# A change to a kernel

A Trainium2 kernel in raw Bass. Each change is traced through the code before it is run; then its result is given, and at the end why.

## The inputs

From the reference program:

~~~python
kernel_name = 'mk_gnn_preln_d1_gnn_r64_40eea1'
~~~

The reference program's inputs, by name, type and shape:

~~~text
x: float32 [100000, 128]
src: int32 [25000]
dst: int32 [25000]
edge_attr_64: float32 [25000, 64]
L0_gnn_msg_w1: float32 [192, 128]
L0_gnn_msg_b1: float32 [128]
L0_gnn_msg_w2: float32 [128, 128]
L0_gnn_msg_b2: float32 [128]
L0_gnn_upd_w1: float32 [256, 128]
L0_gnn_upd_b1: float32 [128]
L0_gnn_upd_w2: float32 [128, 128]
L0_gnn_upd_b2: float32 [128]
~~~

## The kernel

This version passes the check below. Parts that the changes do not touch are left out, as marked.

~~~python
import concourse.bass as bass
from concourse import mybir
from concourse.alu_op_type import AluOpType as ALU
from contextlib import ExitStack
def bass_preln_gnn(
    nc: bass.Bass,
    x: bass.AP,
    src: bass.AP,
    dst: bass.AP,
    edge_attr: bass.AP,
    msg_w1: bass.AP,
    msg_b1: bass.AP,
    msg_w2: bass.AP,
    msg_b2: bass.AP,
    upd_w1: bass.AP,
    upd_b1: bass.AP,
    upd_w2: bass.AP,
    upd_b2: bass.AP,
    out: bass.AP,
):
    f32 = mybir.dt.float32
    bf16 = mybir.dt.bfloat16
    i32 = mybir.dt.int32
    ACT = mybir.ActivationFunctionType
    AX = mybir.AxisListType
    NODES, D = x.shape
    EDGES, DE = edge_attr.shape
    EPS = 1e-5
    P = 128
    T = 16
    GN = P * T
    C = 4
    GE = P * C
    Q = T // 4
    G = -(-NODES // GN)
    LAST = G - 1
    R = 4
    QV = 2
    TV = 9
    AHEAD = 2
    assert 2 * DE == P and C == 4 and T == 16 and 8 < TV < 12
    assert G == -(-EDGES // GE) and LAST % R == 0
    NODE_LAST = NODES - GN
    EDGE_LAST = EDGES - GE
    CARRY_LAST = EDGE_LAST - 1 - (LAST - 1) * GE
    FAR = 1 << 20
    SQD = float(D) ** 0.5
    NT = T + 2 * C
    NB = 65
    FIRST = 2 * AHEAD * C
    STEPS = 8 + 2 + 4 * 4
    LN = 12
    NE = 6
    SB = 10
    SW = EDGES // SB
    HALVES = (SW // 2, SW // 4, SW // 20, SW // 100, SW // 500, 1)
    FLAT = 4 * SW + (4 + SB) * GE + 2
    assert SW * SB == EDGES
    ctx = ExitStack()
    with ctx:
        def sb(name, shape, dt=f32):
            return ctx.enter_context(nc.sbuf_tensor(name, shape, dt))
        def ps(name):
            return ctx.enter_context(nc.psum_tensor(name, [P, 512], f32))
        def sem(name):
            return ctx.enter_context(nc.semaphore(name))
        mask_dram = nc.dram_tensor("mask_dram", [G, GE], bf16, kind="Internal").ap()
        src_sorted = nc.dram_tensor("src_sorted", [EDGES, 1], i32, kind="Internal").ap()
        dst_sorted = nc.dram_tensor("dst_sorted", [EDGES, 1], i32, kind="Internal").ap()
        erow_dram = nc.dram_tensor("erow_dram", [G * GE, D], f32, kind="Internal").ap()
        attr_sorted = nc.dram_tensor("attr_sorted", [EDGES, DE], f32, kind="Internal").ap()
# ... lines 72 to 86 left out
        xin = [sb(f"xin{s}", [P, T, D]) for s in range(R)]
        y = [sb(f"y{s}", [P, T, D]) for s in range(2)]
        hT = [sb(f"hT{s}", [D, 512]) for s in range(2)]
        uT = [sb(f"uT{q}", [D, 4, P]) for q in range(Q)]
# ... lines 91 to 107 left out
        DEXT = FLAT - GE - 2
        dext = flat[0:G, DEXT:DEXT + GE + 2].bitcast(i32)
        d_prev, d_cur, d_next = dext[:, 0:GE], dext[:, 1:GE + 1], dext[:, 2:GE + 2]
        srow = ueT[0:G, :, :].rearrange("g c p -> g (c p)").bitcast(i32)
        gidx = sb("gidx", [G, 1], i32)
        bound = sb("bound", [G, 1])
        lastg = sb("lastg", [G, 1])
# ... lines 115 to 118 left out
        bad_sum = sb("bad_sum", [G, 2])
        mrow = sb("mrow", [G, GE], bf16)
        in_idx, out_idx = sb("in_idx", [P, G, 2, C], i32), sb("out_idx", [P, G, C], i32)
        starts = sb("starts", [P, G, C])
        first_idx = sb("first_idx", [P, 2, AHEAD, C], i32)
        row_idx = sb("row_idx", [P, G, C], i32)
        o_idx = sb("o_idx", [P, C], i32)
        rank_col, src_col, dst_col = (o_idx[0:G, n:n + 1] for n in range(3))
        skip = sb("skip", [P, 1])
# ... lines 128 to 130 left out
        bO = [ps("bO0"), ps("bO1")]
        bM, bE = ps("bM"), ps("bE")
        late_ps = bE[:, C * G:C * G + 1]
        s_x = [sem(f"s_x{s}") for s in range(R)]
        s_ea = [sem(f"s_ea{s}") for s in range(2)]
        s_mask = [sem(f"s_mask{s}") for s in range(2)]
        s_src = [sem(f"s_src{s}") for s in range(R)]
# ... lines 138 to 143 left out
        s_idc, s_bad = sem("s_idc"), sem("s_bad")
        s_sorted_keys = sem("s_sorted_keys")
        s_flag_ps, s_flag = sem("s_flag_ps"), sem("s_flag")
        s_mrow, s_idf, s_idx_ps, s_idx = sem("s_mrow"), sem("s_idf"), sem("s_idx_ps"), sem("s_idx")
# ... lines 148 to 154 left out
        v_seed, a_seed = sem("v_seed"), sem("a_seed")
        s_c2 = sem("s_c2")
        p_hT, p_ea, p_hs, p_hd = sem("p_hT"), sem("p_ea"), sem("p_hs"), sem("p_hd")
        p_pre, p_z, p_m, p_out, p_oute = (sem(n) for n in ("p_pre", "p_z", "p_m", "p_out", "p_oute"))
        a_hT, a_ea, a_hs, a_hd, a_u, a_z, a_ue = (sem(n) for n in ("a_hT", "a_ea", "a_hs", "a_hd", "a_u", "a_z", "a_ue"))
        v_run, v_out, v_oute = sem("v_run"), sem("v_out"), sem("v_oute")
# ... lines 161 to 163 left out
        s_wv, s_xs0 = sem("s_wv"), sem("s_xs0")
        s_ends, s_ends_ps, s_starts = sem("s_ends"), sem("s_ends_ps"), sem("s_starts")
        s_firsts, s_firsts_ps = sem("s_firsts"), sem("s_firsts_ps")
        s_base, s_in_idx, s_late_ps, s_late_flag = sem("s_base"), sem("s_in_idx"), sem("s_late_ps"), sem("s_late_flag")
# ... lines 168 to 170 left out
        s_skip, s_oi = sem("s_skip"), sem("s_oi")
# ... lines 172 to 180 left out
        sf, df, wf, same_next, bad, first = (part[:, n, :] for n in range(6))
        def wait(eng, s, count):
            if not (isinstance(count, int) and count <= 0):
                eng.wait_ge(s, count)
        def filled(i, k, slots):
            return (R // slots) * i + k // slots + 1
        def landed(g):
            return 2 * C * 16 * (g // R + 1) - (C * 16 if g % R == 0 else 0)
        def node_rows(t, base):
            return t[bass.ds(base, GN), :].rearrange("(p t) d -> p t d", t=T)
        def attr_rows(t, base):
            return t[bass.ds(base, GE), :].rearrange("(c p) d -> p c d", c=C)
        def col(v):
            return v.rearrange("(n a) -> n a", a=1)
        WV_LOADS, W_LOADS = 5 * 16, 8 * 16
        c2_quad = c2_rows.rearrange("p (a d) -> p a d", a=1).to_broadcast([P, 4, D])
        def quad_of(bank):
            return bank[:, :].rearrange("p (a d) -> p a d", a=4)
        block = ctx.enter_context(nc.Block())
        @block.sync
        def _(sp):
            def load_x(base, s):
                sp.dma_start(xin[s][:, :, :], node_rows(x, base)).then_inc(s_x[s], 16)
            def load_keys(d):
                for a, b in ((1, 33), (33, LAST)):
                    mid = bass.AP(tensor=d.tensor, offset=d.offset + a * GE - 1, ap=[[GE, b - a], [1, GE + 2]])
                    sp.dma_start(dext[a:b, :], mid).then_inc(s_dext, 16)
                sp.dma_start(dext[0:1, 1:GE + 2], d[0:GE + 1].rearrange("(a n) -> a n", a=1)).then_inc(s_dext, 16)
                sp.dma_start(dext[LAST:G, 0:GE + 1], d[EDGE_LAST - 1:EDGES].rearrange("(a n) -> a n", a=1)).then_inc(s_dext, 16)
            def load_src(v):
                sp.dma_start(srow[0:LAST, :], v[0:LAST * GE].rearrange("(g n) -> g n", n=GE)).then_inc(s_srow, 16)
                sp.dma_start(srow[LAST:G, :], v[EDGE_LAST:EDGES].rearrange("(g n) -> g n", n=GE)).then_inc(s_srow, 16)
            for n, d in enumerate((src, dst)):
                sp.dma_start(raw[n * AHEAD * C:(n + 1) * AHEAD * C, :],
                             d[0:AHEAD * GE].rearrange("(m p) -> m p", p=P)).then_inc(s_raw, 16)
            sp.wait_ge(s_fill, 2)
            load_keys(dst)
            load_src(src)
            sp.wait_ge(v_init, 2)
            for t, v in ((W1b[0][0:DE, :], msg_w1[D:D + DE, :]), (W1b[1][DE:P, :], msg_w1[D:D + DE, :]), (b1[:, :], col(msg_b1))):
                sp.dma_start(t, v).then_inc(s_w, 16)
            sp.wait_ge(s_flag, 1)
            unsorted = sp.value_load(flags[0:1, 0:1])
            with sp.If(unsorted != 0):
                for b in range(SB):
                    if b:
                        sp.wait_ge(r_step[b - 1], STEPS * GE + 1)
                    sp.dma_start(dst_blk, dst[b * SW:(b + 1) * SW].partition_broadcast(G)).then_inc(r_blk, 16)
                sp.wait_ge(r_rank, 1)
                def attr_column(c):
                    rest = edge_attr[0:LAST * GE, :].rearrange("(g n) d -> g n d", n=GE)[:, c, :]
                    sp.dma_start(attr_row[0:LAST, :], rest).then_inc(r_row, 16)
                    sp.dma_start(attr_row[LAST:G, :], edge_attr[bass.ds(c + EDGE_LAST, 1), :]).then_inc(r_row, 16)
# ... lines 234 to 248 left out
            def load_mask(g, s):
                m = mask_dram[bass.ds(g, 1), :].rearrange("a n -> (a n)")
                sp.dma_start(mask[s][:, :], m.partition_broadcast(P)).then_inc(s_mask[s], 16)
            def load_attr(base, s):
                with sp.If(unsorted != 0):
                    sp.dma_start(ea[s][:, :, :], attr_rows(attr_sorted, base)).then_inc(s_ea[s], 16)
                with sp.If(unsorted == 0):
                    sp.dma_start(ea[s][:, :, :], attr_rows(edge_attr, base)).then_inc(s_ea[s], 16)
            load_attr(0, 0)
            load_x(GN, 1)
            load_attr(GE, 1)
            load_x(2 * GN, 2)
            sp.wait_ge(s_mrow, 1)
            sp.dma_start(mask_dram, mrow[:, :]).then_inc(s_mstore, 16)
            sp.wait_ge(s_mstore, 16)
            load_mask(0, 0)
            load_mask(1, 1)
            def keep_rows(g, s):
                sp.wait_ge(v_oute, g + 1)
                sp.dma_start(erow_dram[bass.ds(g * GE, GE), :].rearrange("(p c) d -> p c d", c=C),
                             xd[s][:, :, :]).then_inc(s_keep[s], 16)
            def step(i, k):
                g = R * i + k
                static = isinstance(g, int)
                if not static or g > 0:
                    keep_rows(g - 1, (k - 1) % R)
                if not static or g + 3 <= LAST:
# ... lines 276 to 278 left out
                if not static or g + 2 <= LAST:
# ... lines 280 to 282 left out
                    load_attr(EDGE_LAST if static and g + 2 == LAST else (g + 2) * GE, k % 2)
                sp.wait_ge(v_out, Q * (g + 1))
                sp.dma_start(node_rows(out, g * GN), xin[k % R][:, :, :]).then_inc(s_store[k % R], 16)
            def last_step():
                k = LAST % R
                last_before = (LAST - 1) % R
                keep_rows(LAST - 1, last_before)
                sp.wait_ge(s_store[last_before], 16 * filled(0, LAST - 1, R))
                for q in range(Q):
                    sp.wait_ge(v_out, Q * LAST + q + 1)
                    sp.dma_start(node_rows(out, NODE_LAST)[:, 4 * q:4 * q + 4, :],
                                 xin[k][:, 4 * q:4 * q + 4, :]).then_inc(s_store[k], 16)
            for k in range(R):
                step(0, k)
# ... lines 297 to 306 left out
        def _(pool):
            def carry_wait(n=0):
                pool.tensor_tensor(out=pad[:, n:n + 1], in0=ident[0:1, 0:1], in1=ident[0:1, 0:1], op=ALU.add)
            pool.memset(dext[:, 0:1], -1).then_inc(s_fill, 1)
            pool.memset(dext[:, GE + 1:GE + 2], FAR).then_inc(s_fill, 1)
            pool.iota(gidx[:, :], pattern=[[0, 1]], base=0, channel_multiplier=1).then_inc(s_iota, 1)
            pool.memset(b2[:, :], 0.0).then_inc(s_zero, 1)
            pool.memset(ident[:, :], 0.0).then_inc(s_ident, 1)
# ... lines 315 to 319 left out
            def first_gather(n, t, g, landed_sem):
                for c in range(C):
                    pool.indirect_dma_start(t[:, c, :], None, x,
                                            bass.IndirectOffsetOnAxis(first_idx[:, n, g, c:c + 1], 0)).then_inc(landed_sem, 16)
# ... lines 324 to 342 left out
                def every(v):
                    return v.to_broadcast([G, SW])
# ... lines 345 to 409 left out
            def gather(n, t, g):
                for c in range(C):
                    pool.indirect_dma_start(t[:, c, :], None, x,
                                            bass.IndirectOffsetOnAxis(in_idx[:, g, n, c:c + 1], 0)).then_inc(s_src[g % R], 16)
            def scatter(g, table):
                for c in range(C):
                    pool.indirect_dma_start(out, bass.IndirectOffsetOnAxis(table[:, g, c:c + 1], 0), xd[g % R][:, c, :], None,
                                            bounds_check=NODES - 1, oob_is_err=False).then_inc(s_scat[g % R], 16)
            pool.wait_ge(s_in_idx, 2)
            for g in range(G):
# ... lines 420 to 428 left out
                if g == 1:
                    pool.wait_ge(s_idx, 2)
                    pool.wait_ge(s_late_flag, 1)
                    late = pool.value_load(flags[0:1, 1:2])
                if g > 0:
                    pool.wait_ge(v_oute, g)
                    pool.wait_ge(s_store[(g - 1) % R], 16 * ((g - 1) // R + 1))
                    scatter(g - 1, row_idx)
            for k in range(R):
                pool.wait_ge(s_scat[k], 16 * C * (LAST // R))
            with pool.If(late != 0):
# ... lines 440 to 442 left out
                with pool.Fori(0, LAST) as g:
                    pool.tensor_copy(o_idx[:, :], out_idx[:, g, :]).then_inc(s_oi, 1)
                    pool.dma_start(xd[1][:, :, :], erow_dram[bass.ds(g * GE, GE), :].rearrange("(p c) d -> p c d", c=C)).then_inc(s_back, 16)
                    pool.wait_ge(s_back, 16 * (g + 1))
                    pool.wait_ge(s_oi, g + 1)
                    carry_wait()
                    for c in range(C):
                        pool.indirect_dma_start(out, bass.IndirectOffsetOnAxis(o_idx[:, c:c + 1], 0), xd[1][:, c, :], None,
                                                bounds_check=NODES - 1, oob_is_err=False).then_inc(s_late, 16)
                    pool.wait_ge(s_late, 16 * C * (g + 1))
                    carry_wait(1)
            pool.wait_ge(v_oute, G)
            pool.wait_ge(s_store[LAST % R], 16 * (LAST // R + Q))
            scatter(LAST, out_idx)
            pool.wait_ge(s_scat[LAST % R], 16 * C * (LAST // R + 1))
        @block.scalar
        def _(act):
            def relu_scaled(o, i):
                return nc.scalar.activation(o, i, ACT.Relu, scale=SQD)
            def norm_tiles(s, r, js, first=False):
                for j in js:
                    last = nc.scalar.activation(y[s][:, j, :], xin[r][:, j, :], ACT.Identity,
                                                scale=rstd[s][:, j:j + 1], bias=shift[s][:, j:j + 1])
                    if first and j == TV - 1:
                        last.then_inc(s_y, 1)
                    if j == 3 * T // 4 - 1:
                        last.then_inc(s_y2, 1)
                    if j == T - 1:
                        last.then_inc(s_y3, 1)
            def norm_edges(s, r, js):
                for j in js:
                    t, tile, k = (xs[r], ys, j) if j < C else (xd[r], yd, j - C)
                    last = nc.scalar.activation(tile[s][:, k, :], t[:, k, :], ACT.Identity,
                                                scale=rstd[s][:, T + j:T + j + 1], bias=shift[s][:, T + j:T + j + 1])
                    if k == C - 1:
                        last.then_inc(s_ye, 1)
            act.dma_start(xin[0][:, :, :], node_rows(x, 0)).then_inc(s_x[0], 16)
            act.wait_ge(s_zero, 1)
            for t, v in ((W2[:, :], msg_w2), (U1b[:, :], upd_w1[D:2 * D, :]), (b2[:, 0:1], col(msg_b2)), (b2[:, 32:33], col(msg_b2)),
                         (b2[:, 64:65], col(msg_b2))):
                act.dma_start(t, v).then_inc(s_wv, 16)
            for t, v in ((U1a[:, :], upd_w1[0:D, :]), (c1[:, :], col(upd_b1)), (W1a[:, :], msg_w1[0:D, :]),
                         (U2[:, :], upd_w2), (c2[:, 0:D], upd_b2.partition_broadcast(P))):
                act.dma_start(t, v).then_inc(s_w, 16)
            def root(chain, j=slice(0, NT)):
                act.wait_ge(s_ln, LN * chain + 6)
                nc.scalar.activation(st_root[:, j], st_v[:, j], ACT.Sqrt).then_inc(s_root, 1)
            act.wait_ge(s_w2t_ps, 1)
            nc.scalar.activation(W2T[:, :], bM[:, 0:D], ACT.Copy).then_inc(s_w2t, 1)
            act.wait_ge(s_v_ps, 1)
            nc.scalar.activation(V[:, :], bE[:, 0:D], ACT.Copy).then_inc(s_v, 1)
            nc.scalar.activation(c2[0:NB, D:2 * D], bE[0:NB, D:2 * D], ACT.Copy).then_inc(s_v, 1)
            act.wait_ge(s_sorted_keys, 1)
            nc.scalar.activation(sf, srow[:, :], ACT.Copy).then_inc(s_ends, 1)
            nc.scalar.activation(df, d_cur, ACT.Copy).then_inc(s_ends, 1)
            for n in range(2):
                act.wait_ge(s_ends_ps, n + 1)
                nc.scalar.activation(in_idx[:, :, n, :].rearrange("p g c -> p c g"),
                                     bO[n][:, 0:C * G].rearrange("p (c g) -> p c g", c=C), ACT.Copy).then_inc(s_in_idx, 1)
            root(0, slice(0, T + C))
            act.wait_ge(s_v, 2)
            act.wait_ge(s_w, W_LOADS)
            act.wait_ge(s_ln, LN)
            norm_edges(0, 0, range(C))
            act.wait_ge(p_hT, 1)
            relu_scaled(hT[0][:, :], bT[0][:, :]).then_inc(a_hT, 1)
            act.wait_ge(s_y, 2)
            norm_tiles(0, 0, range(T // 2, T - 4), True)
            def evac_u(g, k):
                act.wait_ge(p_pre, Q * g + k + 1)
                nc.scalar.activation(uT[k][:, :, :].rearrange("d c p -> d (c p)"), bP[0][:, :], ACT.Relu,
                                     bias=c1[:, 0:1]).then_inc(a_u, 1)
            def group(i, k):
                g, s = R * i + k, k % 2
                more = not isinstance(g, int) or g < LAST
                act.wait_ge(p_hT, Q * g + 2)
                relu_scaled(hT[1][:, :], bT[1][:, :]).then_inc(a_hT, 1)
                act.wait_ge(p_ea, g + 1)
                nc.scalar.activation(eaT[:, :], bM[:, 0:2 * P], ACT.Copy).then_inc(a_ea, 1)
                if g == 0:
                    root(1, slice(T + C, NT))
                act.wait_ge(p_hs, g + 1)
                relu_scaled(hsT[:, :], bT[0][:, :]).then_inc(a_hs, 1)
                evac_u(g, 0)
                act.wait_ge(p_hT, Q * g + 3)
                relu_scaled(hT[0][:, :], bT[1][:, :]).then_inc(a_hT, 1)
                if g == 0:
                    act.wait_ge(s_ln, 2 * LN)
                    norm_edges(0, 0, range(C, NE))
                norm_edges(s, k % R, range(NE, 2 * C))
                norm_tiles(s, k % R, range(T - 4, T - 3))
                act.wait_ge(p_z, g + 1)
                nc.scalar.activation(zT[:, :], bP[1][:, :], ACT.Relu, bias=b1[:, 0:1]).then_inc(a_z, 1)
                evac_u(g, 1)
                norm_tiles(s, k % R, range(T - 3, T - 2))
                act.wait_ge(p_hd, g + 1)
                relu_scaled(hdT[:, :], bT[0][:, :]).then_inc(a_hd, 1)
                norm_tiles(s, k % R, range(T - 2, T - 1))
                if g > 0:
                    act.wait_ge(v_out, Q * g)
                    nc.scalar.activation(quad_of(bO[1]), c2_quad, ACT.Copy).then_inc(a_seed, 1)
                if more:
                    root(g + 2)
                norm_tiles(s, k % R, range(T - 1, T))
                evac_u(g, 2)
                act.wait_ge(p_hT, Q * g + 4)
                relu_scaled(hT[1][:, :], bT[1][:, :]).then_inc(a_hT, 1)
                act.wait_ge(v_run, g + 1)
                nc.scalar.activation(ueT[:, :, :].rearrange("d c p -> d (c p)"), run[s][:, :], ACT.Relu,
                                     bias=c1[:, 0:1]).then_inc(a_ue, 1)
                if more:
                    act.wait_ge(s_ln, LN * (g + 3))
                    norm_edges(1 - s, (k + 1) % R, range(0, C))
                evac_u(g, 3)
                if more:
                    norm_edges(1 - s, (k + 1) % R, range(C, NE))
                    act.wait_ge(p_hT, Q * g + 5)
                    relu_scaled(hT[0][:, :], bT[0][:, :]).then_inc(a_hT, 1)
                    norm_tiles(1 - s, (k + 1) % R, range(TV, T - 4))
# ... lines 562 to 564 left out
        def _(dve):
# ... lines 566 to 574 left out
            def stats(r, js):
                for j in js:
                    t, k = (xin[r], j) if j < T else (xs[r], j - T) if j < T + C else (xd[r], j - T - C)
                    last = nc.vector.bn_stats(st[:, j, :], t[:, k, :])
                return last
            dve.wait_ge(s_dext, 64)
            dve.wait_ge(s_fill, 2)
            nc.vector.tensor_tensor(out=bad, in0=d_cur, in1=d_next, op=ALU.is_gt).then_inc(s_idc, 1)
            dve.wait_ge(s_idc, 1)
            nc.vector.reduce_sum(bad_sum[:, 0:1], bad, axis=AX.X).then_inc(s_bad, 1)
            dve.wait_ge(s_flag_ps, 1)
            nc.vector.tensor_copy(flags[0:1, 0:1], bE[0:1, 0:1]).then_inc(s_flag, 1)
            V_ = nc.vector
            dve.wait_ge(s_iota, 1)
            V_.tensor_scalar(base_row[:, :], gidx[:, :], float(GE), float(EDGE_LAST), ALU.mult, ALU.min).then_inc(s_base, 1)
            def ln_variance(chain, s, j=slice(0, NT)):
                n = LN * chain
                dve.wait_ge(s_tiles_stats, 2 * chain if chain else 1)
                V_.tensor_tensor(out=st_dif[:, j], in0=st[:, j, 1], in1=st[:, j, 4], op=ALU.subtract).then_inc(s_ln, 1)
                V_.scalar_tensor_tensor(out=st_q[:, j], in0=st[:, j, 2], scalar=float(D) * EPS, in1=st[:, j, 5],
                                        op0=ALU.add, op1=ALU.add).then_inc(s_ln, 1)
                V_.tensor_tensor(out=st_sum[:, j], in0=st[:, j, 1], in1=st[:, j, 4], op=ALU.add).then_inc(s_ln, 1)
                dve.wait_ge(s_ln, n + 1)
                V_.tensor_tensor(out=st_dd[:, j], in0=st_dif[:, j], in1=st_dif[:, j], op=ALU.mult).then_inc(s_ln, 1)
                dve.wait_ge(s_ln, n + 3)
                V_.tensor_scalar(mean[s][:, j], st_sum[:, j], 0.5, None, ALU.mult).then_inc(s_ln, 1)
                dve.wait_ge(s_ln, n + 4)
                V_.scalar_tensor_tensor(out=st_v[:, j], in0=st_dd[:, j], scalar=float(D) / 4, in1=st_q[:, j],
                                        op0=ALU.mult, op1=ALU.add).then_inc(s_ln, 1)
            def ln_inverse(chain, j=slice(0, NT)):
                dve.wait_ge(s_root, chain + 1)
                V_.reciprocal(st_r[:, j], st_root[:, j]).then_inc(s_ln, 1)
            def ln_newton1(chain, j=slice(0, NT)):
                dve.wait_ge(s_ln, LN * chain + 7)
                V_.scalar_tensor_tensor(out=st_dd[:, j], in0=st_r[:, j], scalar=-0.5, in1=st_r[:, j],
                                        op0=ALU.mult, op1=ALU.mult).then_inc(s_ln, 1)
            def ln_newton2(chain, j=slice(0, NT)):
                dve.wait_ge(s_ln, LN * chain + 8)
                V_.tensor_tensor(out=st_q[:, j], in0=st_dd[:, j], in1=st_v[:, j], op=ALU.mult).then_inc(s_ln, 1)
            def ln_rstd(chain, s, j=slice(0, NT), steps=1):
                dve.wait_ge(s_ln, LN * chain + 9)
                V_.scalar_tensor_tensor(out=rstd[s][:, j], in0=st_q[:, j], scalar=1.5, in1=st_r[:, j],
                                        op0=ALU.add, op1=ALU.mult).then_inc(s_ln, steps)
            def ln_starts(chain, s, g):
                dve.wait_ge(s_ln, LN * chain + 10)
                o = rstd[s][:, T + C:NT]
                V_.tensor_tensor(out=o, in0=o, in1=starts[:, g, :] if isinstance(g, int) else
                                 starts[:, bass.ds(g, 1), :].rearrange("p a c -> p (a c)"), op=ALU.mult).then_inc(s_ln, 1)
            def ln_shift(chain, s, j=slice(0, NT)):
                dve.wait_ge(s_ln, LN * chain + 11)
                V_.scalar_tensor_tensor(out=shift[s][:, j], in0=mean[s][:, j], scalar=-1.0, in1=rstd[s][:, j],
                                        op0=ALU.mult, op1=ALU.mult).then_inc(s_ln, 1)
            def seed(g, q):
                dve.wait_ge(v_out, Q * g + q - 1)
                V_.tensor_copy(quad_of(bO[q % 2]), c2_quad).then_inc(v_seed, 1)
            def norm_tile(s, r, k):
                return V_.tensor_scalar(y[s][:, k, :], xin[r][:, k, :], mean[s][:, k:k + 1], rstd[s][:, k:k + 1],
                                        ALU.subtract, ALU.mult)
            def norm(g, r, q, start=None):
                s = r % 2
                start = 4 * q if start is None else start
                for k in range(start, min(4 * q + 4, TV)):
                    last = norm_tile(s, r, k)
                last.then_inc(s_y, 1)
            dve.wait_ge(s_x[0], 16)
            stats(0, range(T))
            dve.wait_ge(s_sorted_keys, 1)
            V_.tensor_tensor(out=first, in0=d_cur, in1=d_prev, op=ALU.not_equal).then_inc(s_firsts, 1)
            dve.wait_ge(s_gathered, 1)
            dve.wait_ge(s_xs0, C * 16)
            stats(0, range(T, T + C)).then_inc(s_tiles_stats, 1)
            src_tiles = slice(0, T + C)
            ln_variance(0, 0, src_tiles)
            ln_inverse(0, src_tiles)
            ln_newton1(0, src_tiles)
            ln_newton2(0, src_tiles)
            ln_rstd(0, 0, src_tiles, 2)
            ln_shift(0, 0, src_tiles)
            dve.wait_ge(s_ln, LN - 1)
            norm(0, 0, 0)
            norm(0, 0, 1)
            V_.tensor_tensor(out=mrow[:, :], in0=d_cur, in1=d_prev, op=ALU.is_equal).then_inc(s_mrow, 1)
            dve.wait_ge(s_firsts_ps, 1)
            V_.tensor_copy(starts[:, :, :].rearrange("p g c -> p c g"),
                           bE[:, 0:C * G].rearrange("p (c g) -> p c g", c=C)).then_inc(s_starts, 1)
            dve.wait_ge(s_src[0], landed(0))
            dst_tiles = slice(T + C, NT)
            stats(0, range(T + C, NT)).then_inc(s_tiles_stats, 1)
            ln_variance(1, 0, dst_tiles)
            ln_inverse(1, dst_tiles)
            ln_newton1(1, dst_tiles)
            ln_newton2(1, dst_tiles)
            ln_rstd(1, 0, dst_tiles)
            dve.wait_ge(s_starts, 1)
            ln_starts(1, 0, 0)
            ln_shift(1, 0, dst_tiles)
# ... lines 671 to 675 left out
            dve.wait_ge(s_c2, 2)
            V_.tensor_copy(c2_mid[:, :], c2_rest[:, :]).then_inc(s_c2, 1)
            dve.wait_ge(s_c2, 3)
            V_.tensor_tensor(out=c2_rest2[:, :], in0=c2_rest[:, :], in1=c2_mid[:, :], op=ALU.subtract).then_inc(s_c2, 1)
            dve.wait_ge(v_init, 4)
            V_.tensor_copy(bias_parts[0:1, :], c2_hi[0:1, :]).then_inc(s_c2, 1)
            V_.tensor_copy(bias_parts[32:33, :], c2_mid[32:33, :]).then_inc(s_c2, 1)
            dve.wait_ge(s_c2, 4)
            V_.tensor_copy(bias_parts[64:65, :], c2_rest2[64:65, :]).then_inc(s_c2, 1)
            def end_rows():
                V_.tensor_tensor(out=same_next, in0=d_cur, in1=d_next, op=ALU.is_equal).then_inc(s_idc, 1)
                V_.tensor_scalar(bound[:, :], gidx[:, :], float(GN), float(GN), ALU.mult, ALU.add).then_inc(s_idc, 1)
                V_.tensor_scalar(lastg[:, :], gidx[:, :], float(LAST), float(FAR), ALU.is_equal, ALU.mult).then_inc(s_idc, 1)
                dve.wait_ge(s_idc, 4)
                V_.tensor_scalar(bound[:, :], bound[:, :], float(NODE_LAST), lastg[:, 0:1], ALU.min, ALU.add).then_inc(s_idc, 1)
                dve.wait_ge(s_ends, 2)
                V_.scalar_tensor_tensor(out=wf, in0=same_next, scalar=float(FAR), in1=df,
                                        op0=ALU.mult, op1=ALU.add).then_inc(s_idf, 1)
                dve.wait_ge(s_idc, 5)
                V_.tensor_scalar(bad, df, bound[:, 0:1], None, ALU.is_ge).then_inc(s_idc, 1)
                dve.wait_ge(s_idc, 6)
                V_.reduce_sum(bad_sum[:, 1:2], bad, axis=AX.X).then_inc(s_bad, 1)
            def scatter_tables():
                dve.wait_ge(s_idx_ps, 1)
                V_.tensor_copy(out_idx[:, :, :].rearrange("p g c -> p c g"),
                               bE[:, 0:C * G].rearrange("p (c g) -> p c g", c=C)).then_inc(s_idx, 1)
                dve.wait_ge(s_late_ps, 1)
                V_.tensor_copy(flags[0:1, 1:2], late_ps[0:1, :]).then_inc(s_late_flag, 1)
                V_.tensor_scalar(skip[:, :], late_ps, 1.0, float(FAR), ALU.min, ALU.mult).then_inc(s_skip, 1)
                dve.wait_ge(s_skip, 1)
                V_.tensor_scalar(row_idx[:, :, :].rearrange("p g c -> p c g"),
                                 bE[:, 0:C * G].rearrange("p (c g) -> p c g", c=C), skip[:, 0:1], None, ALU.add).then_inc(s_idx, 1)
            def add_out(g, r, q):
                dve.wait_ge(p_out, Q * g + q + 1)
                if q >= 2:
                    dve.wait_ge((s_y2, s_y3)[q - 2], g + 1)
                o = xin[r][:, 4 * q:4 * q + 4, :].rearrange("p t d -> p (t d)")
                V_.tensor_tensor(out=o, in0=bO[q % 2][:, :], in1=o, op=ALU.add).then_inc(v_out, 1)
            def group(i, k):
                g, s = R * i + k, k % 2
                more = not isinstance(g, int) or g < LAST
                if more:
                    nxt = (k + 1) % R
                    dve.wait_ge(s_x[nxt], 16 * filled(i, k + 1, R))
                    dve.wait_ge(s_ln, LN * (g + 2))
                    stats(nxt, range(T)).then_inc(s_tiles_stats, 1)
                    dve.wait_ge(s_src[nxt], landed(g + 1))
                    stats(nxt, range(T, NT)).then_inc(s_tiles_stats, 1)
                    wait(dve, s_ye, 2 * g)
                    wait(dve, s_y, (Q - 1) * g)
                    wait(dve, s_y3, g)
                add_out(g, k % R, 0)
                if more:
                    ln_variance(g + 2, 1 - s)
                seed(g, 2)
                dve.wait_ge(p_m, g + 1)
                wait(dve, v_run, g)
                wait(dve, a_ue, g)
                dve.wait_ge(s_mask[s], 16 * filled(i, k, 2))
                last_col = CARRY_LAST if isinstance(g, int) and g == LAST else GE - 1
                V_.tensor_tensor_scan(run[s][:, :], mask[s][:, :], bM[:, :], run[1 - s][:, last_col:last_col + 1],
                                      ALU.mult, ALU.add).then_inc(v_run, 1)
                if more:
                    ln_inverse(g + 2)
                if more:
                    ln_newton1(g + 2)
                    ln_newton2(g + 2)
                if more:
                    ln_rstd(g + 2, 1 - s)
                    wait(dve, p_hT, Q * g)
                    dve.wait_ge(s_ln, LN * (g + 3) - 2)
                    norm_tile(1 - s, (k + 1) % R, 0)
                    ln_starts(g + 2, 1 - s, g + 1)
                    norm_tile(1 - s, (k + 1) % R, 1)
                    ln_shift(g + 2, 1 - s)
                    norm(g + 1, (k + 1) % R, 0, 2)
                add_out(g, k % R, 1)
                seed(g, 3)
                if g == 0:
                    end_rows()
                if g == 1:
                    scatter_tables()
                if more:
                    norm(g + 1, (k + 1) % R, 1)
                    norm(g + 1, (k + 1) % R, 2)
                add_out(g, k % R, 2)
                if not more:
                    add_out(g, k % R, 3)
                dve.wait_ge(p_oute, g + 1)
                o = xd[k % R][:, :, :]
                V_.tensor_tensor(out=o, in0=bE[:, :].rearrange("p (c d) -> p c d", c=C), in1=o, op=ALU.add).then_inc(v_oute, 1)
                if more:
                    add_out(g, k % R, 3)
                    seed(g, 4)
            dve.wait_ge(v_init, 5)
            for g in range(G):
                group(g // R, g % R)
        @block.tensor
        def _(pe):
            mm = nc.tensor.matmul
            pe.wait_ge(s_ident, 3)
            pe.wait_ge(s_rawf, 1)
            nc.tensor.transpose(bT[1][:, 0:FIRST], rawf, ident[0:FIRST, 0:FIRST]).then_inc(s_first_ps, 1)
            pe.wait_ge(s_bad, 1)
            mm(bE[0:1, 0:1], bad_sum[:, 0:1], ones[0:G, 0:1], start=True, stop=True).then_inc(s_flag_ps, 1)
            pe.wait_ge(s_wv, WV_LOADS)
            nc.tensor.transpose(bM[:, 0:D], W2[:, :], ident[:, :]).then_inc(s_w2t_ps, 1)
            pe.wait_ge(s_w2t, 1)
            pe.wait_ge(s_flag, 1)
            mm(bE[:, 0:D], W2T[:, :], U1b[:, :], start=True, stop=True)
            mm(bE[0:NB, D:2 * D], b2[:, :], U1b[:, :], start=True, stop=True).then_inc(s_v_ps, 1)
            def index_columns(t, bank):
                for c in range(C):
                    last = nc.tensor.transpose(bank[:, c * G:(c + 1) * G], t[:, c * P:(c + 1) * P], ident[0:G, 0:G])
                return last
            def transposed(bank, tiles):
                for k, t in enumerate(tiles):
                    last = nc.tensor.transpose(bank[:, k * P:(k + 1) * P], t, ident[:, :])
                return last
            def quarter(s, q):
                return [y[s][:, k, :] for k in range(4 * q, 4 * q + 4)]
            def update(g, k, h):
                pe.wait_ge(a_hT, Q * g + k + 1)
                mm(bP[0][:, :], U1a[:, :], h[:, :], start=True, stop=True).then_inc(p_pre, 1)
            def bias(bank, g):
                if isinstance(g, int) and g == 0:
                    pe.wait_ge(s_c2, 7)
                    pe.wait_ge(v_init, 3)
                mm(bank[:, :].rearrange("p (a d) -> p a d", a=4), ones_b[:, 0:P],
                   c2_parts.rearrange("n (a d) -> n a d", a=1).to_broadcast([P, 4, D]), start=True, stop=False)
            def output(bank, u, seeded=True):
                for c in range(4):
                    last = mm(bank[:, c * D:(c + 1) * D], u[:, c, :], U2[:, :], start=False, stop=c == 3, skip_group_check=seeded)
                return last
            pe.wait_ge(s_ends, 1)
            index_columns(sf, bO[0]).then_inc(s_ends_ps, 1)
            pe.wait_ge(s_ends, 2)
            index_columns(df, bO[1]).then_inc(s_ends_ps, 1)
            pe.wait_ge(s_v, 2)
            pe.wait_ge(s_firsts, 1)
            index_columns(first, bE).then_inc(s_firsts_ps, 1)
            pe.wait_ge(s_y, 1)
            transposed(bT[0], quarter(0, 0)).then_inc(p_hT, 1)
# ... lines 819 to 821 left out
            def group(i, k):
                g, s = R * i + k, k % 2
                more = not isinstance(g, int) or g < LAST
                pe.wait_ge(s_y, (Q - 1) * g + 2)
                wait(pe, a_hT, Q * g)
                transposed(bT[1], quarter(s, 1)).then_inc(p_hT, 1)
                pe.wait_ge(s_ea[s], 16 * filled(i, k, 2))
                wait(pe, v_run, g)
                transposed(bM, [ea[s][:, c:c + 2, :].rearrange("p c d -> p (c d)") for c in range(0, C, 2)]).then_inc(p_ea, 1)
                wait(pe, a_u, Q * g)
                update(g, 0, hT[0])
                pe.wait_ge(s_ye, 2 * g + 1)
# ... lines 834 to 839 left out
                pe.wait_ge(a_ea, g + 1)
                wait(pe, a_z, g)
                for h in range(2):
                    mm(bP[1][:, :].rearrange("d (j h p) -> d j h p", j=2, h=2)[:, :, h, :], W1b[h][:, :],
                       eaT[:, :].rearrange("d (j p) -> d j p", j=2), start=h == 0, stop=False)
                pe.wait_ge(a_hs, g + 1)
                mm(bP[1][:, :], W1a[:, :], hsT[:, :], start=False, stop=True).then_inc(p_z, 1)
                pe.wait_ge(a_u, Q * g + 1)
                update(g, 1, hT[1])
                pe.wait_ge(s_ye, 2 * g + 2)
                transposed(bT[0], [yd[s][:, c, :] for c in range(C)]).then_inc(p_hd, 1)
                if g == 0:
                    bias(bO[0], g)
                    bias(bO[1], g)
                wait(pe, v_seed, 3 * g)
                output(bO[0], uT[0], g > 0).then_inc(p_out, 1)
                if isinstance(g, int) and g == 0:
                    pe.wait_ge(s_c2, 7)
                mm(bM[:, :], vb_parts, ones_b[:, :], start=True, stop=False)
                pe.wait_ge(a_z, g + 1)
                mm(bM[:, :], V[:, :], zT[:, :], start=False, stop=False)
                pe.wait_ge(a_hd, g + 1)
                mm(bM[:, :], U1a[:, :], hdT[:, :], start=False, stop=True).then_inc(p_m, 1)
                pe.wait_ge(a_u, Q * g + 2)
                update(g, 2, hT[0])
                if g == 1:
                    pe.wait_ge(v_oute, 1)
                    pe.wait_ge(s_idf, 1)
                    index_columns(wf, bE).then_inc(s_idx_ps, 1)
                    pe.wait_ge(s_bad, 2)
                    mm(late_ps, ones[0:G, :], bad_sum[:, 1:2], start=True, stop=True).then_inc(s_late_ps, 1)
                pe.wait_ge(s_y3, g + 1)
                transposed(bT[1], quarter(s, 3)).then_inc(p_hT, 1)
                wait(pe, a_seed, g)
                output(bO[1], uT[1], g > 0).then_inc(p_out, 1)
                pe.wait_ge(v_seed, 3 * g + 1)
                pe.wait_ge(a_u, Q * g + 3)
                update(g, 3, hT[1])
                output(bO[0], uT[2]).then_inc(p_out, 1)
                if more:
                    pe.wait_ge(s_y, (Q - 1) * g + 4)
                    transposed(bT[0], quarter(1 - s, 0)).then_inc(p_hT, 1)
                def update_edges():
                    wait(pe, v_oute, g)
                    if g == 0:
                        pe.wait_ge(s_starts, 1)
                    if g == 1:
                        pe.wait_ge(s_idx, 2)
                        pe.wait_ge(s_late_flag, 1)
                    bias(bE, g)
                    pe.wait_ge(a_ue, g + 1)
                    output(bE, ueT, False).then_inc(p_oute, 1)
                if more:
                    update_edges()
                pe.wait_ge(v_seed, 3 * g + 2)
                pe.wait_ge(a_u, Q * g + 4)
                output(bO[1], uT[3]).then_inc(p_out, 1)
                if not more:
                    update_edges()
            for g in range(G):
                group(g // R, g % R)
_INS = ['x', 'src', 'dst', 'edge_attr_64', 'L0_gnn_msg_w1', 'L0_gnn_msg_b1', 'L0_gnn_msg_w2', 'L0_gnn_msg_b2',
        'L0_gnn_upd_w1', 'L0_gnn_upd_b1', 'L0_gnn_upd_w2', 'L0_gnn_upd_b2']
def kernel(**inputs):
    import numpy as _np
    import concourse.bacc as _bacc
# ... lines 906 to 909 left out
    for name in _INS:
        a = _np.ascontiguousarray(inputs[name])
        arrays[f"in_{name}_dram"] = a
        args.append(nc.dram_tensor(f"in_{name}_dram", a.shape, _mybir.dt.from_np(a.dtype), kind="ExternalInput").ap())
    x = arrays["in_x_dram"]
    args.append(nc.dram_tensor("out_dram", x.shape, _mybir.dt.from_np(x.dtype), kind="ExternalOutput").ap())
# ... lines 916 to 919 left out
~~~

## The check

Each version is built for the chip and then run in the instruction-level simulator with its race detector on. The run must end, and the outputs must be finite and agree with the reference within bounds. A version can fail by a data race, a semaphore race, a deadlock, NaN or inf, wrong values, a read of memory that it has not written, or a refusal by the build. The simulator fills memory that was never written with NaN and refuses most reads of bytes that still belong to an earlier tile. The race detector takes semaphore waits and drains, with what follows from them, as order. Queue order serves between TensorE's matmuls and transposes, except in the row-tile case below; on another engine it does not order a compute instruction's write after an earlier compute instruction's read, whatever the distance. It also counts as data races, when nothing orders them, two engines on one PSUM bank and 32-partition quadrant, reads included; two matmuls from different row tiles of one tiling mode into one bank and quadrant; and two Pool instructions in which different Q7 cores both read or both write the same 16 partitions, the cores being counted from each operand's start partition. A wait on an engine's compute instruction covers its earlier compute instructions. Most reads of SBUF or PSUM bytes last written under another tensor's name are refused, padding included.

## Change 1, to the kernel above

~~~diff
--- before.py
+++ after.py
@@ -215,6 +215,7 @@
                              d[0:AHEAD * GE].rearrange("(m p) -> m p", p=P)).then_inc(s_raw, 16)
             sp.wait_ge(s_fill, 2)
             load_keys(dst)
+            load_x(0, 0)
             load_src(src)
             sp.wait_ge(v_init, 2)
             for t, v in ((W1b[0][0:DE, :], msg_w1[D:D + DE, :]), (W1b[1][DE:P, :], msg_w1[D:D + DE, :]), (b1[:, :], col(msg_b1))):
@@ -255,14 +256,16 @@
                 with sp.If(unsorted == 0):
                     sp.dma_start(ea[s][:, :, :], attr_rows(edge_attr, base)).then_inc(s_ea[s], 16)
             load_attr(0, 0)
-            load_x(GN, 1)
             load_attr(GE, 1)
-            load_x(2 * GN, 2)
             sp.wait_ge(s_mrow, 1)
             sp.dma_start(mask_dram, mrow[:, :]).then_inc(s_mstore, 16)
+            sp.wait_ge(s_xs0, C * 16)
+            load_x(GN, 1)
             sp.wait_ge(s_mstore, 16)
             load_mask(0, 0)
             load_mask(1, 1)
+            sp.wait_ge(s_src[0], landed(0))
+            load_x(2 * GN, 2)
             def keep_rows(g, s):
                 sp.wait_ge(v_oute, g + 1)
                 sp.dma_start(erow_dram[bass.ds(g * GE, GE), :].rearrange("(p c) d -> p c d", c=C),
@@ -476,7 +479,6 @@
                                                 scale=rstd[s][:, T + j:T + j + 1], bias=shift[s][:, T + j:T + j + 1])
                     if k == C - 1:
                         last.then_inc(s_ye, 1)
-            act.dma_start(xin[0][:, :, :], node_rows(x, 0)).then_inc(s_x[0], 16)
             act.wait_ge(s_zero, 1)
             for t, v in ((W2[:, :], msg_w2), (U1b[:, :], upd_w1[D:2 * D, :]), (b2[:, 0:1], col(msg_b2)), (b2[:, 32:33], col(msg_b2)),
                          (b2[:, 64:65], col(msg_b2))):
@@ -499,6 +501,8 @@
                 act.wait_ge(s_ends_ps, n + 1)
                 nc.scalar.activation(in_idx[:, :, n, :].rearrange("p g c -> p c g"),
                                      bO[n][:, 0:C * G].rearrange("p (c g) -> p c g", c=C), ACT.Copy).then_inc(s_in_idx, 1)
+            act.wait_ge(s_firsts, 1)
+            nc.scalar.activation(mrow[:, :], first, ACT.Copy, scale=-1.0, bias=1.0).then_inc(s_mrow, 1)
             root(0, slice(0, T + C))
             act.wait_ge(s_v, 2)
             act.wait_ge(s_w, W_LOADS)
@@ -541,10 +545,19 @@
                 if g > 0:
                     act.wait_ge(v_out, Q * g)
                     nc.scalar.activation(quad_of(bO[1]), c2_quad, ACT.Copy).then_inc(a_seed, 1)
-                if more:
-                    root(g + 2)
                 norm_tiles(s, k % R, range(T - 1, T))
                 evac_u(g, 2)
+                if more:
+                    root(g + 2)
+                if g == 0:
+                    act.wait_ge(s_idx_ps, 1)
+                    act.wait_ge(s_skip, 1)
+                    act.wait_ge(s_late_flag, 1)
+                    nc.scalar.activation(out_idx[:, :, :].rearrange("p g c -> p c g"),
+                                         bE[:, 0:C * G].rearrange("p (c g) -> p c g", c=C), ACT.Copy).then_inc(s_idx, 1)
+                    nc.scalar.activation(row_idx[:, :, :].rearrange("p g c -> p c g"),
+                                         bE[:, 0:C * G].rearrange("p (c g) -> p c g", c=C), ACT.Identity,
+                                         bias=skip[:, 0:1]).then_inc(s_idx, 1)
                 act.wait_ge(p_hT, Q * g + 4)
                 relu_scaled(hT[1][:, :], bT[1][:, :]).then_inc(a_hT, 1)
                 act.wait_ge(v_run, g + 1)
@@ -653,7 +666,6 @@
             dve.wait_ge(s_ln, LN - 1)
             norm(0, 0, 0)
             norm(0, 0, 1)
-            V_.tensor_tensor(out=mrow[:, :], in0=d_cur, in1=d_prev, op=ALU.is_equal).then_inc(s_mrow, 1)
             dve.wait_ge(s_firsts_ps, 1)
             V_.tensor_copy(starts[:, :, :].rearrange("p g c -> p c g"),
                            bE[:, 0:C * G].rearrange("p (c g) -> p c g", c=C)).then_inc(s_starts, 1)
@@ -682,29 +694,20 @@
             V_.tensor_copy(bias_parts[32:33, :], c2_mid[32:33, :]).then_inc(s_c2, 1)
             dve.wait_ge(s_c2, 4)
             V_.tensor_copy(bias_parts[64:65, :], c2_rest2[64:65, :]).then_inc(s_c2, 1)
-            def end_rows():
-                V_.tensor_tensor(out=same_next, in0=d_cur, in1=d_next, op=ALU.is_equal).then_inc(s_idc, 1)
-                V_.tensor_scalar(bound[:, :], gidx[:, :], float(GN), float(GN), ALU.mult, ALU.add).then_inc(s_idc, 1)
-                V_.tensor_scalar(lastg[:, :], gidx[:, :], float(LAST), float(FAR), ALU.is_equal, ALU.mult).then_inc(s_idc, 1)
-                dve.wait_ge(s_idc, 4)
-                V_.tensor_scalar(bound[:, :], bound[:, :], float(NODE_LAST), lastg[:, 0:1], ALU.min, ALU.add).then_inc(s_idc, 1)
-                dve.wait_ge(s_ends, 2)
-                V_.scalar_tensor_tensor(out=wf, in0=same_next, scalar=float(FAR), in1=df,
-                                        op0=ALU.mult, op1=ALU.add).then_inc(s_idf, 1)
-                dve.wait_ge(s_idc, 5)
-                V_.tensor_scalar(bad, df, bound[:, 0:1], None, ALU.is_ge).then_inc(s_idc, 1)
-                dve.wait_ge(s_idc, 6)
-                V_.reduce_sum(bad_sum[:, 1:2], bad, axis=AX.X).then_inc(s_bad, 1)
-            def scatter_tables():
-                dve.wait_ge(s_idx_ps, 1)
-                V_.tensor_copy(out_idx[:, :, :].rearrange("p g c -> p c g"),
-                               bE[:, 0:C * G].rearrange("p (c g) -> p c g", c=C)).then_inc(s_idx, 1)
+            V_.tensor_tensor(out=same_next, in0=d_cur, in1=d_next, op=ALU.is_equal).then_inc(s_idc, 1)
+            V_.tensor_scalar(bound[:, :], gidx[:, :], float(GN), float(GN), ALU.mult, ALU.add).then_inc(s_idc, 1)
+            V_.tensor_scalar(lastg[:, :], gidx[:, :], float(LAST), float(FAR), ALU.is_equal, ALU.mult).then_inc(s_idc, 1)
+            dve.wait_ge(s_idc, 4)
+            V_.tensor_scalar(bound[:, :], bound[:, :], float(NODE_LAST), lastg[:, 0:1], ALU.min, ALU.add).then_inc(s_idc, 1)
+            dve.wait_ge(s_ends, 2)
+            V_.scalar_tensor_tensor(out=wf, in0=same_next, scalar=float(FAR), in1=df,
+                                    op0=ALU.mult, op1=ALU.add).then_inc(s_idf, 1)
+            dve.wait_ge(s_idc, 5)
+            V_.tensor_scalar(bad_sum[:, 1:2], d_cur[:, GE - 1:GE], bound[:, 0:1], None, ALU.is_ge).then_inc(s_bad, 1)
+            def late_rows():
                 dve.wait_ge(s_late_ps, 1)
+                V_.tensor_scalar(skip[:, :], late_ps, 1.0, float(FAR), ALU.min, ALU.mult).then_inc(s_skip, 1)
                 V_.tensor_copy(flags[0:1, 1:2], late_ps[0:1, :]).then_inc(s_late_flag, 1)
-                V_.tensor_scalar(skip[:, :], late_ps, 1.0, float(FAR), ALU.min, ALU.mult).then_inc(s_skip, 1)
-                dve.wait_ge(s_skip, 1)
-                V_.tensor_scalar(row_idx[:, :, :].rearrange("p g c -> p c g"),
-                                 bE[:, 0:C * G].rearrange("p (c g) -> p c g", c=C), skip[:, 0:1], None, ALU.add).then_inc(s_idx, 1)
             def add_out(g, r, q):
                 dve.wait_ge(p_out, Q * g + q + 1)
                 if q >= 2:
@@ -727,7 +730,6 @@
                 add_out(g, k % R, 0)
                 if more:
                     ln_variance(g + 2, 1 - s)
-                seed(g, 2)
                 dve.wait_ge(p_m, g + 1)
                 wait(dve, v_run, g)
                 wait(dve, a_ue, g)
@@ -735,6 +737,8 @@
                 last_col = CARRY_LAST if isinstance(g, int) and g == LAST else GE - 1
                 V_.tensor_tensor_scan(run[s][:, :], mask[s][:, :], bM[:, :], run[1 - s][:, last_col:last_col + 1],
                                       ALU.mult, ALU.add).then_inc(v_run, 1)
+                if g == 0:
+                    late_rows()
                 if more:
                     ln_inverse(g + 2)
                 if more:
@@ -750,11 +754,6 @@
                     ln_shift(g + 2, 1 - s)
                     norm(g + 1, (k + 1) % R, 0, 2)
                 add_out(g, k % R, 1)
-                seed(g, 3)
-                if g == 0:
-                    end_rows()
-                if g == 1:
-                    scatter_tables()
                 if more:
                     norm(g + 1, (k + 1) % R, 1)
                     norm(g + 1, (k + 1) % R, 2)
@@ -766,7 +765,7 @@
                 V_.tensor_tensor(out=o, in0=bE[:, :].rearrange("p (c d) -> p c d", c=C), in1=o, op=ALU.add).then_inc(v_oute, 1)
                 if more:
                     add_out(g, k % R, 3)
-                    seed(g, 4)
+                    seed(g + 1, 0)
             dve.wait_ge(v_init, 5)
             for g in range(G):
                 group(g // R, g % R)
@@ -851,7 +850,7 @@
                 if g == 0:
                     bias(bO[0], g)
                     bias(bO[1], g)
-                wait(pe, v_seed, 3 * g)
+                wait(pe, v_seed, g)
                 output(bO[0], uT[0], g > 0).then_inc(p_out, 1)
                 if isinstance(g, int) and g == 0:
                     pe.wait_ge(s_c2, 7)
@@ -862,8 +861,8 @@
                 mm(bM[:, :], U1a[:, :], hdT[:, :], start=False, stop=True).then_inc(p_m, 1)
                 pe.wait_ge(a_u, Q * g + 2)
                 update(g, 2, hT[0])
-                if g == 1:
-                    pe.wait_ge(v_oute, 1)
+                if g == 0:
+                    pe.wait_ge(s_starts, 1)
                     pe.wait_ge(s_idf, 1)
                     index_columns(wf, bE).then_inc(s_idx_ps, 1)
                     pe.wait_ge(s_bad, 2)
@@ -872,18 +871,17 @@
                 transposed(bT[1], quarter(s, 3)).then_inc(p_hT, 1)
                 wait(pe, a_seed, g)
                 output(bO[1], uT[1], g > 0).then_inc(p_out, 1)
-                pe.wait_ge(v_seed, 3 * g + 1)
+                pe.wait_ge(v_out, Q * g + 1)
+                bias(bO[0], g)
                 pe.wait_ge(a_u, Q * g + 3)
                 update(g, 3, hT[1])
-                output(bO[0], uT[2]).then_inc(p_out, 1)
+                output(bO[0], uT[2], False).then_inc(p_out, 1)
                 if more:
                     pe.wait_ge(s_y, (Q - 1) * g + 4)
                     transposed(bT[0], quarter(1 - s, 0)).then_inc(p_hT, 1)
                 def update_edges():
                     wait(pe, v_oute, g)
                     if g == 0:
-                        pe.wait_ge(s_starts, 1)
-                    if g == 1:
                         pe.wait_ge(s_idx, 2)
                         pe.wait_ge(s_late_flag, 1)
                     bias(bE, g)
@@ -891,9 +889,10 @@
                     output(bE, ueT, False).then_inc(p_oute, 1)
                 if more:
                     update_edges()
-                pe.wait_ge(v_seed, 3 * g + 2)
+                pe.wait_ge(v_out, Q * g + 2)
+                bias(bO[1], g)
                 pe.wait_ge(a_u, Q * g + 4)
-                output(bO[1], uT[3]).then_inc(p_out, 1)
+                output(bO[1], uT[3], False).then_inc(p_out, 1)
                 if not more:
                     update_edges()
             for g in range(G):
~~~

### Trace

1. Hunks in order.
 - sp: `load_x(0, 0)` goes after `load_keys(dst)`. `load_x(GN, 1)` moves behind `s_mrow` and `s_xs0`; `load_x(2 * GN, 2)` moves behind `s_src[0]`.
 - act: the xin[0] DMA is removed. mrow is now written from `first`. `root(g + 2)` moves behind `evac_u(g, 2)`. At g == 0 ACT fills out_idx and row_idx from bE.
 - dve: the mrow op is removed. end_rows becomes straight prelude code with a one-column `bad_sum[:, 1:2]`. late_rows runs at g == 0 after the scan. seed(g,2) and seed(g,3) are gone; seed(g,4) becomes seed(g+1,0).
 - pe: v_seed is counted once per group. index_columns(wf, bE) and late_ps move from g == 1 to g == 0. `bias` on bO[0] and bO[1] replaces two seeds. The s_idx and s_late_flag waits move to g == 0.

2. xin[0]. Its first reader is DVE, behind `dve.wait_ge(s_x[0], 16)`. The ACT reads in `norm_tiles(0, 0, ...)` lost their own queue's DMA, but `act.wait_ge(s_y, 2)` follows DVE norms issued after that wait. Before the load, sp waits only for `s_fill`, which Pool raises with its first instructions. This is ordered and cannot stall.

3. Can the new sp waits close a cycle? s_xs0 >= 64 comes from first_gather on Pool, fed by raw, the PE transpose and first_idx; none of these needs xin[1]. s_src[0] >= landed(0) = 2*4*16 - 64 = 64 comes from the g = 0 destination gather, also a first_gather on Pool. The Pool lines just before that gather are left out (324 to 342). Before group 0, DVE waits for s_src[0] and not for s_x[1]; group 0 then waits for s_x[1] and later for mask[0], both issued before sp's s_src wait. No printed cycle.

4. mrow. ACT waits s_firsts 1, raised by DVE on `first` = not_equal. mrow = -1*first + 1 is the same 0/1 as is_equal. Copy takes immediates, and ACTIVATE computes func(scale*in + bias). d_prev at row 0 is the -1 fill, as before. sp's `s_mrow` wait then depends on ACT reaching this point: s_w2t_ps and s_v_ps (weights loaded by ACT itself, s_flag from DVE), s_sorted_keys, s_ends_ps, s_firsts. DVE raises s_firsts after s_x[0], which is queued early. PE needs s_firsts only after its two s_ends transposes. Progress holds.

5. Prelude end_rows. s_idc: 1 from the first `bad`, then three more make 4; the wait at 4 covers same_next, bound and lastg. The bound update makes 5, and the wait at 5 precedes the new compare. wf reads df behind s_ends 2. The compare reads only the last key of each row. Keys are sorted by then, so the last is the row's maximum; the LAST row's bound carries FAR = 1048576 and never fires. The sum becomes 0 or 1 per row, while its users test `late != 0` and min with 1, so nothing changes. s_bad reaches 2, as PE expects. Is the part storage free this early? Its allocation is left out, but sf, df, bad and first in the same `part` are already written before this point, and d_cur was live later in the old code.

6. bE at g = 0. Old contents: V and c2 columns (ACT read, s_v 2), then `first` columns read by DVE (s_starts). PE now waits s_starts 1 before `index_columns(wf, bE)`, so no DVE read overlaps. Then s_idf, s_idx_ps, s_bad 2, and the late_ps matmul raises s_late_ps. That start=True matmul clears bits, not data, so the index columns stay readable. DVE reads late_ps twice after s_late_ps; ACT waits s_idx_ps, s_skip and s_late_flag before touching bE. Thus PE, DVE and ACT take turns on the bank. PE's `bias(bE, g)` waits s_idx 2 and s_late_flag 1, both reads finished. No collision.

7. Is there a deadlock around those waits at g = 0? PE reaches late_ps after update(0,2), which needs a_hT 3 and a_u 2; ACT gives both before its norm_tiles for T-1. ACT: evac_u(0,2) needs p_pre 3, issued before index_columns. root(2) waits s_ln 30, from ln_variance(2), which DVE issues before the scan. The scan needs p_m 1, earlier on PE, plus mask[0], with v_run and a_ue counts of 0. late_rows then waits s_late_ps, whose inputs are s_starts, s_idf, s_bad from DVE's own prelude. ACT issues root(2) ahead of its s_skip wait, so DVE's ln_inverse(2) is served. The chain terminates.

8. Table values. out_idx is the fp32 transposed wf in i32, at most about 2^20 plus a node number, exact in fp32. row_idx adds skip, a [P,1] bias, 0 or 2^20, also exact. Identity with a pointer bias is legal, and in_idx already shows ACT writing i32 from PSUM. Pool reads both tables behind s_idx 2 at g == 1. skip is ordered by s_skip.

9. Seeds. v_seed gets one increment per DVE group: before group g's first output the wait is g, so 0 for g=0, 1 for g=1, and LAST for the last. seed(g+1,0) waits v_out >= 4(g+1)-1 = 4g+3, the read of bO[0] by add_out(g,2). Its write therefore follows that read. Do the has_written bits allow accumulation onto it? The last matmuls there are bias with start=True across all 512 columns, then outputs, so every bit is set; output with start=False adds. ACT's bO[1] seed waits v_out 4g, and the bits there are likewise set by bias(bO[1]).

10. New biases. `pe.wait_ge(v_out, Q * g + 1)` covers add_out(g,0) reading bO[0] before start=True overwrites it. `Q * g + 2` covers bO[1] likewise. Middle trip g=5: v_out 21, then 22. DVE reaches add_out(g,1) after the scan (p_m, earlier on PE), root (ACT, after p_pre 4g+3, earlier on PE), the new norms (hT transposes, earlier on PE) and p_out 4g+2, also earlier. ACT root is behind s_y3's own tile only. No cycle; for LAST, the `more` parts drop out and the same holds. bias is not added twice: the old DVE seed of that quarter is gone, and the bf16 parts hi, mid, rest carry the fp32 constant as on bE. c2_parts readiness (s_c2 7) was waited at g=0.

11. Moved root. st_v is read by ACT before DVE's next ln_variance, since ln_inverse waits s_root; st_root is rewritten only after s_ln LN*(g+2)+6, past the previous reciprocal. norm_tiles(T-1) reads rstd[s], while DVE writes the other slot. The removed PE wait at g == 1 on v_oute 1 is still inside update_edges through `wait(pe, v_oute, g)`.

12. Weighing. No fault found in the printed lines. The riskiest new access is ACT's read of bE at g = 0 between the PE and DVE uses; `act.wait_ge(s_late_flag, 1)` and PE's `s_idx 2` close it. What remains is the left-out Pool loop and part storage, and Copy with an immediate bias. The forecast is a pass.

Verdict before the run: it passes the check (chance of passing: 85 in 100).

### Result

The version passed the check. It also gave the right result on a Trainium2 chip.

## Why change 1 passed

A near version failed with a data race:

~~~text
PsumBankConflict: PSUM bank conflict (core 0): Activation READ(bE) and the earlier DVE READ(bE) both use PSUM bank 7, partitions 0-31, and nothing orders them: the earlier instruction is DVE instruction #115 and engine Activation is only synchronized with DVE instructions through #112.
Prior Instruction I-6559 : DVE TensorCopy out=[dt.int32@flags_set+1:[[2, 1], [1, 1]]] in=[dt.float32@bE_set+196:[[512, 1], [1, 1]]]  update:S[s_late_flag]++1
Current Instruction I-4172 : ACT Activation wait:S[s_idx_ps]>=1 out=[dt.int32@out_idx_set:[[196, 128], [1, 4], [4, 49]]] in=[dt.float32@bE_set:[[512, 128], [1, 196]], 0, 1, 0] func=ActivationFunctionType.Copy  update:S[s_idx]++1
~~~

From that version to this one:

~~~diff
--- before.py
+++ after.py
@@ -552,7 +552,8 @@
                 if g == 0:
                     act.wait_ge(s_idx_ps, 1)
+                    act.wait_ge(s_skip, 1)
+                    act.wait_ge(s_late_flag, 1)
                     nc.scalar.activation(out_idx[:, :, :].rearrange("p g c -> p c g"),
                                          bE[:, 0:C * G].rearrange("p (c g) -> p c g", c=C), ACT.Copy).then_inc(s_idx, 1)
-                    act.wait_ge(s_skip, 1)
                     nc.scalar.activation(row_idx[:, :, :].rearrange("p g c -> p c g"),
                                          bE[:, 0:C * G].rearrange("p (c g) -> p c g", c=C), ACT.Identity,
~~~

The riskiest place is bank `bE` in group 0. PE fills it with `index_columns(wf, bE)` and `late_ps`. DVE then reads `late_ps` twice in `late_rows`, first for `skip`, then for `flags[0:1, 1:2]`. The change moves both table reads to ACT, so two engines now read one bank.

The deciding rule comes from the check and the Trainium skill's PSUM page: two engines on one bank and 32-partition quadrant need an order, reads included.

The near version waited only for `s_idx_ps` before the `out_idx` read, and only for `s_skip` before `row_idx`. `s_idx_ps` is raised before the `late_ps` matmul, so it covers neither DVE read. The message names the pair: the DVE TensorCopy that updates `s_late_flag` and the ACT Copy waiting `S[s_idx_ps]>=1`, bank 7, partitions 0-31. `s_skip` would not have covered that copy either, because it is issued after the `skip` instruction.

Here `act.wait_ge(s_skip, 1)` and `act.wait_ge(s_late_flag, 1)` precede both ACT reads; the second covers both DVE reads. In the kernel before the change, DVE alone read the tables and `late_ps`, so no such pair existed. At the other end, PE's `s_idx` 2 and `s_late_flag` 1 waits hold back `bias(bE, g)`. The skill says the hardware raises `PSUM_COLLISION` and does not arbitrate; the near version on a chip is not run.

The trace in hindsight. The forecast was right. Step 6 decided it: it lists ACT's three waits and PE's `s_idx` 2 and `s_late_flag` 1, and step 12 picks the same access as riskiest. Step 9 is false at "v_seed gets one increment per DVE group": `seed(g+1, 0)` stands under `if more`, so group LAST gives none; the total is LAST, which its last wait needs. Step 10 is false at "ACT root is behind s_y3's own tile only": it also follows `evac_u(g, 2)`, whose wait is `p_pre` 4g+3. Steps 3 and 5 rested in part on the left-out Pool lines and the `part` allocation; the pass settles both doubts for the simulated run, and the chip result was right.

To carry over. When PSUM reads move to another engine, list every earlier read of that bank and quadrant by other engines, and check that the new reader waits for the last of them on each engine, not just for the producer or an earlier reader.
